# A change to a kernel

A Trainium2 kernel in Tile for eight cores. Each change is traced through the code before it is run; then its result is given, and at the end why.

## The inputs

From the reference program:

~~~python
kernel_name = 'mk_flamingo_gated_d1_seqx_r4_d9bd2f'
~~~

The reference program's inputs, by name, type and shape, before any split over the cores:

~~~text
x: bfloat16 [4, 1024, 256]
ctx_768: bfloat16 [4, 154, 192]
g_xattn: bfloat16 [1]
g_ffn: bfloat16 [1]
L0_xattn_Wq: bfloat16 [256, 1024]
L0_xattn_Wk: bfloat16 [192, 1024]
L0_xattn_Wv: bfloat16 [192, 1024]
L0_xattn_Wo: bfloat16 [1024, 256]
L0_xattn_bo: bfloat16 [256]
L0_ffn_up: bfloat16 [8, 512, 256]
L0_ffn_gate: bfloat16 [8, 512, 256]
L0_ffn_down: bfloat16 [8, 256, 512]
L0_ffn_router: bfloat16 [8, 256]
L0_ffn_w_up_s: bfloat16 [512, 256]
L0_ffn_w_gate_s: bfloat16 [512, 256]
L0_ffn_w_down_s: bfloat16 [256, 512]
~~~

## The kernel

This version passes the check below.

~~~python
import concourse.bass as bass
from concourse import mybir
from concourse.libnrt import PhysicalAddress, get_dma_mask_from_physical, logical_to_physical_core_id
from concourse.masks import make_identity
F32 = mybir.dt.float32
F16 = mybir.dt.float16
BF = mybir.dt.bfloat16
I32 = mybir.dt.int32
ACT = mybir.ActivationFunctionType
ALU = mybir.AluOpType
AX = mybir.AxisListType
EN = mybir.EngineType
PSUM = bass.MemoryType.PSUM
B4 = ("core_a", "core_b")
ALL = ("core_a", "core_b", "hbm")
NS = 1024
def input_shard_spec():
    return {
        "x": (B4, "hbm", None),
        "ctx_768": (B4, None, None),
        "L0_ffn_up": (ALL, None, None),
        "L0_ffn_gate": (ALL, None, None),
        "L0_ffn_down": (ALL, None, None),
        "L0_ffn_w_up_s": (ALL, None),
        "L0_ffn_w_gate_s": (ALL, None),
        "L0_ffn_w_down_s": (ALL, None),
    }
def send_mask(src, dst, node):
    return get_dma_mask_from_physical(logical_to_physical_core_id(src, node), logical_to_physical_core_id(dst, node))
def kernel(tc, ins, outs):
    with tc.manual_schedule(engines={EN.PE, EN.DVE, EN.Activation}):
        _body(tc, ins, outs)
def _body(tc, ins, outs):
    nc = tc.nc
    out = outs[0]
    mm = nc.tensor.matmul
    act = nc.scalar.activation
    V = nc.vector
    groups = [list(range(8))]
    sk = dict(skip_group_check=True)
    with (
        tc.tile_pool(name="cst", bufs=1) as cst,
        tc.tile_pool(name="wrk", bufs=2) as wrk,
        tc.tile_pool(name="acc", bufs=1, space=PSUM) as accp,
        tc.tile_pool(name="ps", bufs=6, space=PSUM) as psp,
    ):
        def PS(shape, dt=F32):
            return psp.tile(shape, dt, name="p1")
        att_cm = tc.tile_pool(name="att", bufs=1)
        att = att_cm.__enter__()
        xt = cst.tile([128, 4, 256], BF, name="xt")
        xsrc = ins["x"][0].rearrange("(p t) d -> p t d", t=4)
        nc.sync.dma_start(out=xt[:, 0:2, :], in_=xsrc[:, 0:2, :])
        nc.scalar.dma_start(out=xt[:, 2:4, :], in_=xsrc[:, 2:4, :])
        wk = att.tile([96, 2, 1024], BF, name="wk")
        nc.scalar.dma_start(out=wk[:], in_=ins["L0_xattn_Wk"].rearrange("(k p) n -> p k n", p=96))
        cm = att.tile([77, 2, 192], BF, name="cm")
        nc.sync.dma_start(out=cm[:], in_=ins["ctx_768"][0].rearrange("(p a) d -> p a d", a=2))
        wq = att.tile([128, 2, 1024], BF, name="wq")
        nc.sync.dma_start(out=wq[:], in_=ins["L0_xattn_Wq"].rearrange("(k p) n -> p k n", p=128))
        gld = att.tile([128, 4, 256], BF, name="gld")
        uld = att.tile([128, 4, 256], BF, name="uld")
        dld = att.tile([128, 2, 512], BF, name="dld")
        sgu = att.tile([128, 256], BF, name="sgu")
        sdl = att.tile([128, 128], BF, name="sdl")
        wv = att.tile([96, 2, 1024], BF, name="wv")
        nc.sync.dma_start(out=wv[:], in_=ins["L0_xattn_Wv"].rearrange("(k p) n -> p k n", p=96))
        nc.sync.dma_start(out=gld[:], in_=ins["L0_ffn_gate"][0].rearrange("(m p) c -> p m c", p=128))
        nc.sync.dma_start(out=uld[:], in_=ins["L0_ffn_up"][0].rearrange("(m p) c -> p m c", p=128))
        nc.sync.dma_start(out=dld[:], in_=ins["L0_ffn_down"][0].rearrange("(m p) c -> p m c", p=128))
        wo = att.tile([128, 8, 256], BF, name="wo")
        nc.sync.dma_start(out=wo[:], in_=ins["L0_xattn_Wo"].rearrange("(k p) n -> p k n", p=128))
        rt = att.tile([128, 256], BF, name="rt")
        gx = cst.tile([128, 1], BF, name="gx")
        gf = cst.tile([128, 1], BF, name="gf")
        bo = att.tile([1, 256], BF, name="bo")
        nc.scalar.preload_act_table_set("natural_log_exp_and_others")
        eps = cst.tile([128, 1], F32, name="eps")
        V.memset(eps[:], 1e-5)
        warm = att.tile([128, 512], BF, name="warm")
        V.memset(warm[:], 0.0)
        idb = cst.tile([128, 128], BF, name="idb")
        make_identity(nc, idb[:])
        nc.gpsimd.memset(rt[:], 0.0)
        nc.gpsimd.dma_start(out=rt[0:8, :], in_=ins["L0_ffn_router"][:, :])
        nc.gpsimd.dma_start(out=gx[:], in_=ins["g_xattn"][:].unsqueeze(0).partition_broadcast(128))
        nc.gpsimd.dma_start(out=gf[:], in_=ins["g_ffn"][:].unsqueeze(0).partition_broadcast(128))
        nc.gpsimd.dma_start(out=bo[:], in_=ins["L0_xattn_bo"][:].unsqueeze(0))
        idh = cst.tile([128, 128], F16, name="idh")
        def heat(n):
            wps = PS([128, 512])
            for i in range(n):
                mm(wps[:], warm[:, 0:128], warm[:], start=True, stop=True)
        heat(7)
        def layernorm(src, dst, nm, nact, between):
            mv = cst.tile([128, 4, 2], F32, name=nm + "mv")
            sts = [wrk.tile([128, 6], F32, name="%sst%d" % (nm, t)) for t in range(3)]
            ln = cst.tile([128, 4], F32, name=nm + "ln")
            rs = cst.tile([128, 4], F32, name=nm + "rs")
            sq = wrk.tile([128, 256], F32, name="sq")
            sum3 = cst.tile([128, 1], F32, name=nm + "sum")
            nm3 = cst.tile([128, 1], F32, name=nm + "nm")
            nmr = cst.tile([128, 2], F32, name=nm + "nmr")
            def rstd(a, b):
                act(ln[:, a:b], mv[:, a:b, 1], ACT.Ln, bias=eps[:])
                act(rs[:, a:b], ln[:, a:b], ACT.Exp, scale=-0.5)
            def apply(t):
                V.tensor_scalar(dst[:, t, :], src(t), mv[:, t, 0:1], rs[:, t:t + 1], op0=ALU.subtract, op1=ALU.mult)
            if nact:
                V.bn_stats(sts[2][:], src(2))
            act(sq[:], src(3), ACT.Copy, accum_out=sum3[:])
            act(nm3[:], sum3[:], ACT.Copy, scale=-1.0 / 4096)
            for t in range(2):
                V.bn_stats(sts[t][:], src(t))
            for t in range(2):
                V.bn_aggr(mv[:, t, :], sts[t][:])
            if nact == 0:
                rstd(0, 2)
                V.bn_stats(sts[2][:], src(2))
            act(sq[:], src(3), ACT.Square, scale=1.0 / 16, bias=nm3[:], accum_out=mv[:, 3, 1:2])
            V.tensor_scalar(mv[:, 3, 0:1], nm3[:], -16.0, None, op0=ALU.mult)
            V.bn_aggr(mv[:, 2, :], sts[2][:])
            rstd(2 - nact, 4)
            between()
            if nact:
                V.scalar_tensor_tensor(nmr[:], mv[:, 2:4, 0], -1.0, rs[:, 2:4], op0=ALU.mult, op1=ALU.mult)
                for t in range(2, 4):
                    act(dst[:, t, :], src(t), ACT.Identity, scale=rs[:, t:t + 1], bias=nmr[:, t - 2:t - 1])
            for t in range(4 - nact):
                apply(t)
            return rs
        def tanh_g(g, nm):
            e = cst.tile([128, 1], F32, name=nm + "e")
            act(e[:], g[:], ACT.Exp, scale=2.0)
            V.tensor_scalar(e[:], e[:], 1.0, None, op0=ALU.add)
            r = cst.tile([128, 1], F32, name=nm + "r")
            V.reciprocal(r[:], e[:])
            t = cst.tile([128, 1], F32, name=nm)
            V.tensor_scalar(t[:], r[:], -2.0, 1.0, op0=ALU.mult, op1=ALU.add)
            return t
        V.tensor_copy(idh[:], idb[:])
        xln = att.tile([128, 4, 256], F16, name="xln")
        cT = att.tile([96, 2, 154], BF, name="cT")
        def ctx_T():
            for k in range(2):
                p = PS([96, 2, 78], BF)
                for a in range(2):
                    nc.tensor.transpose(p[:, a, 0:77], cm[:, a, 96 * k:96 * k + 96], idb[0:77, 0:77])
                nc.scalar.copy(cT[:, k, :].rearrange("p (a j) -> p a j", a=2), p[:, :, 0:77])
        layernorm(lambda t: xt[:, t, :], xln, "l1", 0, ctx_T)
        KR = att.tile([128, 8, 128], F16, name="KR")
        nc.gpsimd.memset(KR[:], 0.0)
        Vm = att.tile([128, 16, 65], F16, name="Vm")
        Vr = att.tile([128, 16, 65], F16, name="Vr")
        nc.gpsimd.memset(Vm[:, :, 64:65], 1.0)
        nc.gpsimd.memset(Vr[:], 0.0)
        for q in range(4):
            nc.gpsimd.memset(Vr[32 * q:32 * q + 26, q::4, 64:65], 1.0)
        nc.gpsimd.dma_start(out=sgu[0:64, :], in_=ins["L0_ffn_w_gate_s"][:, :])
        nc.gpsimd.dma_start(out=sgu[64:128, :], in_=ins["L0_ffn_w_up_s"][:, :])
        for k in range(4):
            nc.gpsimd.dma_start(out=sdl[32 * k:32 * k + 32, :], in_=ins["L0_ffn_w_down_s"][:, 128 * k:128 * k + 128])
        def iota_f(shape, pattern, nm, dt=F32, base=0, mult=0):
            t = cst.tile(shape, dt, name=nm)
            nc.gpsimd.iota(t[:], pattern=pattern, base=base, channel_multiplier=mult,
                           allow_small_or_imprecise_dtypes=True)
            return t
        slot_i = iota_f([128, NS], [[1, NS]], "slot_i", F16)
        part_i = iota_f([128, 8], [[128, 8]], "part_i", mult=1)
        wgt_e = iota_f([128, 4, 8], [[0, 4], [-1, 8]], "wgt_e", base=8)
        thr = iota_f([128, 8, 7], [[0, 8], [64, 7]], "thr", base=64)
        doff = iota_f([128, 8], [[-64, 8]], "doff", base=448 - 1024)
        blk_i = iota_f([1, 8, 8], [[1, 8], [0, 8]], "blk_i")
        e64 = cst.tile([128, 32], F16, name="e64")
        nc.gpsimd.memset(e64[:], 0.0)
        nc.gpsimd.iota(e64[0:1, :], pattern=[[0, 4], [64, 8]], base=0, channel_multiplier=0,
                       allow_small_or_imprecise_dtypes=True)
        upper = cst.tile([128, 128], F16, name="upper")
        ones = cst.tile([128, 128], F16, name="ones")
        below = cst.tile([128, 8, 8], F32, name="below")
        nc.gpsimd.memset(ones[:], 1.0)
        nc.gpsimd.memset(below[:], 1.0)
        nc.gpsimd.affine_select(out=upper[:], in_=ones[:], pattern=[[1, 128]], compare_op=ALU.is_gt, fill=0.0,
                                base=0, channel_multiplier=-1)
        nc.gpsimd.affine_select(out=below[:], in_=below[:], pattern=[[1, 8], [-1, 8]], compare_op=ALU.is_gt, fill=0.0,
                                base=0, channel_multiplier=0)
        heat(3)
        tgx = tanh_g(gx, "tgx")
        tgf = tanh_g(gf, "tgf")
        bos = att.tile([128, 256], F16, name="bos")
        nc.gpsimd.memset(bos[:], 0.0)
        nc.gpsimd.tensor_scalar(bos[0:1, :], bo[:], tgx[0:1, :], None, op0=ALU.mult)
        KT = att.tile([128, 8, 128], F16, name="KT")
        xT = att.tile([128, 2, 512], F16, name="xT")
        pr = PS([128, 8, 26])
        def K(n):
            p = PS([128, 4, 128])
            for i in range(4):
                m = 4 * n + i
                for k in range(2):
                    w = wk[:, k, 128 * m:128 * m + 128]
                    mm(p[:, i, :], w, cT[:, k, 0:128], start=(i == 0 and k == 0), stop=k == 1, **sk)
                    mm(pr[:, m, :], w, cT[:, k, 128:154], start=(m == 0 and k == 0), stop=k == 1, **sk)
            nc.scalar.copy(KT[:, 4 * n:4 * n + 4, :], p[:])
        K(0)
        for k in range(2):
            p = PS([128, 512], F16)
            for t in range(4):
                nc.tensor.transpose(p[:, t * 128:(t + 1) * 128], xln[:, t, k * 128:(k + 1) * 128], idh[:])
            V.tensor_copy(xT[:, k, :], p[:])
        K(1)
        for hb in range(2):
            d = KR[64 * hb:64 * hb + 64, :, :]
            d = bass.AP(d.tensor, d.offset + 32 * hb, [list(d.ap[0]), [256, 4], [192, 2], [1, 26]])
            V.tensor_copy(d, pr[64 * hb:64 * hb + 64, :, :].rearrange("p (a i) j -> p a i j", i=2))
        QT = att.tile([128, 8, 512], F16, name="QT")
        O = att.tile([128, 4, 1024], F16, name="O")
        OT = att.tile([128, 8, 512], F16, name="OT")
        rcp = att.tile([128, 16, 4], F32, name="rcp")
        PT = {}
        x2p = [accp.tile([128, 2, 256], F32, name="x2p%d" % h) for h in range(2)]
        def X2(t):
            return x2p[t // 2][:, t % 2, :]
        def Q(m):
            p = PS([128, 512])
            for k in range(2):
                mm(p[:], wq[:, k, 128 * m:128 * m + 128], xT[:, k, :], start=k == 0, stop=k == 1)
            (V.tensor_copy if m in (1, 3) else nc.scalar.copy)(QT[:, m, :], p[:])
        def Sr(g):
            p = PS([128, 512])
            for i in range(2):
                mm(p[:], KR[:, 2 * g + i, :], QT[:, 2 * g + i, :], start=i == 0, stop=i == 1)
            t = wrk.tile([128, 512], BF, name="PTr")
            act(t[:], p[:], ACT.Exp, scale=0.125)
            PT[g] = [t]
        def Sm(g):
            ps = []
            for i in range(2):
                for j in range(2):
                    ps.append(PS([128, 512]))
                    r = slice(64 * j, 64 * j + 64)
                    mm(ps[-1][:], KT[r, 2 * g + i, :], QT[r, 2 * g + i, :], start=True, stop=True)
            for q in range(4):
                t = wrk.tile([128, 512], BF, name="PTm%d" % q)
                act(t[:], ps[q][:], ACT.Exp, scale=0.125)
                PT[g].append(t)
        def norm(g, t, p):
            V.tensor_tensor(O[:, t, 256 * g:256 * g + 256].rearrange("p (h d) -> p h d", d=64), p[:, :, 0:64],
                            rcp[:, 4 * g + t, :].unsqueeze(2).broadcast_to([128, 4, 64]), op=ALU.mult)
        def norm_act(g, t, p):
            for q in range(4):
                act(O[:, t, 256 * g + 64 * q:256 * g + 64 * q + 64], p[:, q, 0:64], ACT.Copy,
                    scale=rcp[:, 4 * g + t, q:q + 1])
        def AV(g, t):
            ts = slice(128 * t, 128 * t + 128)
            p = PS([128, 4, 65])
            mm(p[:], PT[g][0][:, ts], Vr[:, 4 * g:4 * g + 4, :], start=True, stop=False, **sk)
            for j in range(4):
                mm(p[:, j, :], PT[g][1 + j][:, ts], Vm[:, 4 * g + j, :], start=False, stop=j == 3, **sk)
            V.reciprocal(rcp[:, 4 * g + t, :], p[:, :, 64])
            return g, t, p
        def AVs(g):
            a = [AV(g, 0), AV(g, 1)]
            norm_act(*a[1])
            norm(*a[0])
            a += [AV(g, 2), AV(g, 3)]
            norm(*a[2])
            norm(*a[3])
        def T(m, more=None):
            p = PS([128, 512], F16)
            if more:
                more()
            for t in range(4):
                nc.tensor.transpose(p[:, 128 * t:128 * t + 128], O[:, t, 128 * m:128 * m + 128], idh[:])
            if m < 6:
                (nc.scalar.copy if m in (1, 3, 4, 5) else V.tensor_copy)(OT[:, m, :], p[:])
            else:
                nc.scalar.copy(OT[:, m, 0:256], p[:, 0:256])
                V.tensor_copy(OT[:, m, 256:512], p[:, 256:512])
        def Xin():
            for t in range(4):
                mm(X2(t), idb[:], xt[:, t, :], start=t % 2 == 0, stop=False, **sk)
                mm(X2(t), ones[:], bos[:], start=False, stop=False, **sk)
        def Wo(m):
            for t in range(4):
                mm(X2(t), OT[:, m, 128 * t:128 * t + 128], wos[:, m, :], start=False, stop=m == 7, **sk)
        def Vproj():
            p = PS([128, 4, 64])
            wvh = wv[:].rearrange("p k (g q d) -> p k g q d", q=4, d=64)
            for k in range(2):
                for q in range(4):
                    mm(p[32 * q:32 * q + 26, :, :], cT[:, k, 128:154], wvh[:, k, :, q, :], start=k == 0, stop=k == 1,
                       **sk)
            for q in range(4):
                V.tensor_copy(Vr[32 * q:32 * q + 26, q::4, 0:64], p[32 * q:32 * q + 26, :, :])
            for n in range(2):
                p = PS([128, 512])
                for k in range(2):
                    mm(p[:], cT[:, k, 0:128], wv[:, k, 512 * n:512 * n + 512], start=k == 0, stop=k == 1)
                (nc.scalar.copy if n == 0 else V.tensor_copy)(
                    Vm[:, 8 * n:8 * n + 8, 0:64], p[:].rearrange("p (h d) -> p h d", d=64))
        mineA = att.tile([128, 2432], BF, name="mineA")
        mineB = att.tile([128, 1024], BF, name="mineB")
        wA = cst.tile([128, 8, 2432], BF, name="wA")
        wB = cst.tile([128, 8, 1024], BF, name="wB")
        res = cst.tile([128, 1024], BF, name="res")
        def trGU(j):
            w = (gld, uld)[j]
            for k in range(2):
                p = PS([128, 512], BF)
                for m in range(4):
                    nc.tensor.transpose(p[:, 128 * m:128 * m + 128], w[:, m, 128 * k:128 * k + 128], idb[:])
                o = (2 * j + k) * 512
                V.tensor_copy(mineA[:, o:o + 512], p[:])
        def trS():
            p = PS([128, 384], BF)
            for k in range(2):
                nc.tensor.transpose(p[:, 128 * k:128 * k + 128], sgu[:, 128 * k:128 * k + 128], idb[:])
            nc.tensor.transpose(p[:, 256:384], sdl[:], idb[:])
            V.tensor_copy(mineA[:, 2048:2432], p[:])
        def trD():
            for hp in range(2):
                p = PS([128, 512], BF)
                for k in range(2):
                    for c in range(2):
                        nc.tensor.transpose(p[:, (2 * k + c) * 128:(2 * k + c) * 128 + 128],
                                            dld[:, c, 128 * (2 * hp + k):128 * (2 * hp + k) + 128], idb[:])
                V.tensor_copy(mineB[:, 512 * hp:512 * hp + 512], p[:])
        Q(0)
        Q(1)
        Q(2)
        trGU(0)
        Q(3)
        Sr(0)
        Sm(0)
        Vproj()
        Sr(1)
        Sm(1)
        trGU(1)
        norm(*AV(0, 0))
        trS()
        norm(*AV(0, 1))
        trD()
        with tc.collective(replica_groups=groups, shared_outs=[wA[:], wB[:]], sems=2) as cc:
            i0 = cc.remote_dma_broadcast_einops(wA[:], mineA[:], remote_sem=cc.sems[0], repeat="R p f -> S p R f")
            i1 = cc.remote_dma_broadcast_einops(wB[:], mineB[:], remote_sem=cc.sems[1], repeat="R p f -> S p R f")
            cc.wait_inc(cc.sems[0], i0, acquire=[wA[:]])
            cc.wait_inc(cc.sems[1], i1, acquire=[wB[:]])
        Q(4)
        Q(5)
        norm(*AV(0, 2))
        norm(*AV(0, 3))
        wos = att.tile([128, 8, 256], F16, name="wos")
        V.tensor_scalar(wos[:], wo[:], tgx[:], None, op0=ALU.mult)
        Sr(2)
        Sm(2)
        Xin()
        Q(6)
        Q(7)
        T(0)
        T(1)
        rT = cst.tile([128, 2, 8], BF, name="rT")
        p = PS([128, 2, 128], BF)
        for k in range(2):
            nc.tensor.transpose(p[:, k, :], rt[:, 128 * k:128 * k + 128], idb[:])
        V.tensor_copy(rT[:], p[:, :, 0:8])
        AVs(1)
        Sr(3)
        Sm(3)
        Wo(0)
        Wo(1)
        T(2)
        T(3)
        AVs(2)
        Wo(2)
        Wo(3)
        AVs(3)
        T(4)
        T(5)
        good = att.tile([128, 2, 64], F16, name="good")
        for i, (lim, op) in enumerate(((1e30, ALU.is_lt), (1e-30, ALU.is_gt))):
            nc.gpsimd.tensor_scalar(good[:, i, :], rcp[:].rearrange("p a b -> p (a b)"), lim, None, op0=op)
        Prz = att.tile([128, 128], BF, name="Prz")
        nc.gpsimd.memset(Prz[:], 0.0)
        wS = cst.tile([128, 4, 512], BF, name="wS")
        for j in range(2):
            nc.gpsimd.tensor_copy(wS[:, 2 * j:2 * j + 2, :].rearrange("p k (r f) -> p k r f", f=64),
                                  wA[:, :, 2048:2304].rearrange("p r (k j f) -> p j k r f", k=2, j=2)[:, j])
        T(6)
        Wo(4)
        ngood = cst.tile([1, 1], F32, name="ngood")
        badi = cst.tile([1, 1], I32, name="badi")
        def count():
            p = PS([128, 128])
            mm(p[:], ones[:], good[:].rearrange("p a b -> p (a b)"), start=True, stop=True)
            V.tensor_reduce(ngood[:], p[0:1, :], axis=AX.X, op=ALU.add)
            V.tensor_scalar(badi[:], ngood[:], 16383.5, None, op0=ALU.is_lt)
        T(7, count)
        for m in (5, 6, 7):
            Wo(m)
        _, bad = nc.values_load_multi_w_load_instructions(
            badi[0:1, 0:1], engines=[EN.PE, EN.DVE, EN.Activation, EN.Pool, EN.SP], min_val=0, max_val=1,
            skip_runtime_bounds_check_because="result of a comparison")
        with tc.If(bad[0] > 0, preferred_fallthrough_block=False):
            Kb = att.tile([128, 2, 2, 154], F16, name="Kb")
            Qg = att.tile([128, 2, 512], F16, name="Qg")
            Vg = att.tile([128, 2, 4, 64], F16, name="Vg")
            V.memset(Kb[:], 0.0)
            with tc.For_i(0, 4) as gi:
                V.tensor_copy(Qg[:], QT[:, bass.ds(gi * 2, 2), :])
                for i in range(2):
                    for j in range(2):
                        r, c = slice(64 * j, 64 * j + 64), 64 * i + 32 * j
                        V.tensor_copy(Kb[r, i:i + 1, j, 0:128], KT[r, bass.ds(gi * 2 + i, 1), :])
                        V.tensor_copy(Kb[r, i:i + 1, j, 128:154], KR[r, bass.ds(gi * 2 + i, 1), c:c + 26])
                V.tensor_copy(Vg[:, 0, :, :], Vm[:, bass.ds(gi * 4, 4), 0:64])
                V.tensor_copy(Vg[:, 1, :, :], Vr[:, bass.ds(gi * 4, 4), 0:64])
                sPTm = att.tile([128, 4, 512], BF, name="sPTm")
                sPTr = att.tile([128, 512], BF, name="sPTr")
                for t in range(4):
                    ts = slice(128 * t, 128 * t + 128)
                    d = att.tile([128, 2, 2, 154], F32, name="sd")
                    mx1 = wrk.tile([128, 2, 2], F32, name="smx1")
                    for i in range(2):
                        ps = PS([128, 2, 154])
                        mm(ps[:], Qg[:, i, ts], Kb[:, i, :, :], start=True, stop=True)
                        V.tensor_reduce(mx1[:, i, :], ps[:], axis=AX.X, op=ALU.max)
                        V.tensor_tensor(d[:, i, :, :], ps[:], mx1[:, i, :].unsqueeze(2).broadcast_to([128, 2, 154]),
                                        op=ALU.subtract)
                    act(d[:], d[:], ACT.Exp, scale=0.125)
                    sm = wrk.tile([128, 2, 2], F32, name="ssm")
                    V.tensor_reduce(sm[:], d[:], axis=AX.X, op=ALU.add)
                    V.reciprocal(sm[:], sm[:])
                    Pm = att.tile([128, 2, 2, 128], BF, name="sPm")
                    V.tensor_tensor(Pm[:], d[:, :, :, 0:128], sm[:].unsqueeze(3).broadcast_to([128, 2, 2, 128]),
                                    op=ALU.mult)
                    V.tensor_tensor(Prz[:].rearrange("p (i j c) -> p i j c", i=2, j=2)[:, :, :, 0:26],
                                    d[:, :, :, 128:154], sm[:].unsqueeze(3).broadcast_to([128, 2, 2, 26]), op=ALU.mult)
                    p = PS([128, 4, 128], BF)
                    for q in range(4):
                        nc.tensor.transpose(p[:, q, :], Pm[:, q // 2, q % 2, :], idb[:])
                    V.tensor_copy(sPTm[:, :, ts], p[:])
                    p = PS([128, 128], BF)
                    nc.tensor.transpose(p[:], Prz[:], idb[:])
                    V.tensor_copy(sPTr[:, ts], p[:])
                for i in range(2):
                    p = PS([128, 512])
                    for j in range(2):
                        h = 2 * i + j
                        mm(p[64 * j:64 * j + 64, :], Vg[:, 1, h, :], sPTr[:], start=True, stop=False, **sk)
                        mm(p[64 * j:64 * j + 64, :], Vg[:, 0, h, :], sPTm[:, h, :], start=False, stop=True, **sk)
                    V.tensor_copy(OT[:, bass.ds(gi * 2 + i, 1), :].rearrange("p a f -> p (a f)"), p[:])
            Xin()
            for m in range(8):
                Wo(m)
        xl2 = cst.tile([128, 4, 256], F16, name="xl2")
        x2T = cst.tile([128, 2, 512], F16, name="x2T")
        heat(7)
        rs2 = layernorm(X2, xl2, "l2", 2, lambda: None)
        att_cm.__exit__(None, None, None)
        ffn_cm = tc.tile_pool(name="ffn", bufs=1, reuse_waits="tile")
        ffn = ffn_cm.__enter__()
        og = ffn.tile([128, 8, 1024], BF, name="og")
        lg = PS([128, 4, 8])
        hS = ffn.tile([128, 4, 512], BF, name="hS")
        def tr2(h):
            p = PS([128, 2, 256], F16)
            for k in range(2):
                for i in range(2):
                    nc.tensor.transpose(p[:, k, 128 * i:128 * i + 128], xl2[:, 2 * h + i, 128 * k:128 * k + 128], idh[:])
            V.tensor_copy(x2T[:, :, 256 * h:256 * h + 256], p[:])
        def logits(h):
            for t in (2 * h, 2 * h + 1):
                for k in range(2):
                    mm(lg[:, t, :], x2T[:, k, 128 * t:128 * t + 128], rT[:, k, :], start=(t == 0 and k == 0),
                       stop=k == 1, **sk)
        def shared_ug(m, more=None):
            ps = []
            for j in range(2):
                p = PS([128, 512])
                for k in range(2):
                    mm(p[:], wS[:, 2 * j + k, 128 * m:128 * m + 128], x2T[:, k, :], start=k == 0, stop=k == 1)
                ps.append(p)
                if more and j == 0:
                    more()
            sg = wrk.tile([128, 512], BF, name="sgs")
            act(sg[:], ps[0][:], ACT.Silu)
            su = wrk.tile([128, 512], F32, name="sus")
            act(su[:], ps[1][:], ACT.Copy, scale=tgf[:])
            nc.gpsimd.tensor_tensor(hS[:, m, :], sg[:], su[:], op=ALU.mult)
        heat(2)
        tr2(0)
        tr2(1)
        dum = cst.tile([128, 1], F32, name="dum")
        act(dum[:], rs2[:, 3:4], ACT.Silu)
        heat(2)
        logits(0)
        logits(1)
        shared_ug(0)
        mx = cst.tile([128, 4], F32, name="mx")
        V.tensor_reduce(mx[:], lg[:], axis=AX.X, op=ALU.max)
        key = cst.tile([128, 4, 8], F32, name="key")
        V.tensor_tensor(key[:], lg[:], mx[:].unsqueeze(2).broadcast_to([128, 4, 8]), op=ALU.is_equal)
        V.tensor_tensor(key[:], key[:], wgt_e[:], op=ALU.mult)
        km = cst.tile([128, 4], F32, name="km")
        V.tensor_reduce(km[:], key[:], axis=AX.X, op=ALU.max)
        oh = cst.tile([128, 4, 8], F16, name="oh")
        V.tensor_tensor(oh[:], wgt_e[:], km[:].unsqueeze(2).broadcast_to([128, 4, 8]), op=ALU.is_equal)
        rk = PS([128, 2, 5, 8])
        def ranks():
            mm(rk[:, :, 0:4, :], upper[:], oh[:].unsqueeze(1).broadcast_to([128, 2, 4, 8]), start=True, stop=False,
               **sk)
            for t in range(4):
                mm(rk[:, :, t + 1:5, :], ones[:],
                   oh[:, t, :].unsqueeze(1).unsqueeze(1).broadcast_to([128, 2, 4 - t, 8]),
                   start=False, stop=False, **sk)
            mm(rk[:, 1, 0:4, :].rearrange("p t e -> p (t e)"), ones[:], e64[:], start=False, stop=True, **sk)
        shared_ug(1, ranks)
        rk0 = rk[:, 0, 0:4, :]
        rk1 = rk[:, 1, 0:4, :]
        gm = cst.tile([128, 4, 8], F32, name="gm")
        V.tensor_scalar(gm[:], rk0, 64.0, 1024.0, op0=ALU.is_ge, op1=ALU.mult)
        p1 = cst.tile([128, 4, 8], F32, name="pp1")
        V.tensor_tensor(p1[:], gm[:], rk1, op=ALU.add)
        V.tensor_tensor(p1[:], p1[:], oh[:], op=ALU.mult)
        pos0 = cst.tile([128, 4], F32, name="pos0")
        V.tensor_reduce(pos0[:], p1[:], axis=AX.X, op=ALU.add)
        perm = ffn.tile([128, 4, NS], F16, name="perm")
        for t in range(4):
            V.tensor_scalar(perm[:, t, 0:512], slot_i[:, 0:512], pos0[:, t:t + 1], None, op0=ALU.is_equal)
        gt = cst.tile([128, 8, 7], F32, name="gt")
        V.tensor_tensor(gt[:], rk[:, 0, 4, :].unsqueeze(2).broadcast_to([128, 8, 7]), thr[:], op=ALU.is_gt)
        nblk = cst.tile([128, 8], F32, name="nblk")
        V.tensor_reduce(nblk[:], gt[:], axis=AX.X, op=ALU.add)
        bm = cst.tile([128, 8, 8], F32, name="bm")
        V.tensor_tensor(bm[:], below[:], nblk[:].unsqueeze(1).broadcast_to([128, 8, 8]), op=ALU.mult)
        gmo = cst.tile([128, 4, 8], F32, name="gmo")
        V.scalar_tensor_tensor(gmo[:], rk0, 64.0, oh[:], op0=ALU.is_ge, op1=ALU.mult)
        base = cst.tile([128, 8], F32, name="base")
        V.tensor_reduce(base[:], bm[:], axis=AX.X, op=ALU.add)
        bo8 = cst.tile([128, 8], F32, name="bo8")
        V.scalar_tensor_tensor(bo8[:], base[:], 64.0, doff[:], op0=ALU.mult, op1=ALU.add)
        p3 = cst.tile([128, 4, 8], F32, name="pp3")
        V.tensor_tensor(p3[:], gmo[:], bo8[:].unsqueeze(1).broadcast_to([128, 4, 8]), op=ALU.mult)
        pos1 = cst.tile([128, 4], F32, name="pos1")
        V.tensor_reduce(pos1[:], p3[:], axis=AX.X, op=ALU.add)
        pos = cst.tile([128, 4], F32, name="pos")
        V.tensor_tensor(pos[:], pos0[:], pos1[:], op=ALU.add)
        end = cst.tile([1, 8], F32, name="end")
        V.tensor_tensor(end[:], base[0:1, :], nblk[0:1, :], op=ALU.add)
        le = cst.tile([1, 8, 8], F32, name="le")
        V.tensor_tensor(le[:], end[:].unsqueeze(1).broadcast_to([1, 8, 8]), blk_i[:], op=ALU.is_le)
        eid = cst.tile([1, 8], F32, name="eid")
        V.tensor_reduce(eid[:], le[:], axis=AX.X, op=ALU.add)
        reg = cst.tile([1, 9], I32, name="reg")
        V.tensor_scalar(reg[:, 0:8], eid[:], 7.0, None, op0=ALU.min)
        V.tensor_copy(reg[:, 8:9], end[:, 7:8])
        dg = ffn.tile([128, 4, 128], F16, name="dg")
        for t in range(4):
            V.tensor_scalar(dg[:, t, :], idh[:], pos[:, t:t + 1], None, op0=ALU.mult)
        for t in range(4):
            V.tensor_scalar(perm[:, t, 512:1024], slot_i[:, 512:1024], pos[:, t:t + 1], None, op0=ALU.is_equal)
        _, eids = nc.values_load_multi_w_load_instructions(
            reg[0:1, 0:8], engines=[EN.SP, EN.Pool], min_val=0, max_val=7,
            skip_runtime_bounds_check_because="clamped to 0..7 when computed")
        wX = ffn.tile([128, 6, 3072], BF, name="wX")
        def copy_weights(c, eng):
            f = nc.gpsimd.tensor_copy if eng == 0 else nc.sync.dma_start
            f(wX[:, c % 6:c % 6 + 1, 0:2048], wA[:, bass.ds(eids[c], 1), 0:2048])
            f(wX[:, c % 6:c % 6 + 1, 2048:3072], wB[:, bass.ds(eids[c], 1), :])
        for c in range(5):
            copy_weights(c, c % 3)
        shared_ug(2)
        xs = ffn.tile([128, 2, NS], F16, name="xs")
        ys = ffn.tile([128, 8, 256], BF, name="ys")
        posr = ffn.tile([128, 512], F16, name="posr")
        permT = ffn.tile([128, 8, 512], BF, name="permT")
        def gather(a, b):
            for k in range(2):
                p = PS([128, b - a])
                for t in range(4):
                    mm(p[:], xl2[:, t, 128 * k:128 * k + 128], perm[:, t, a:b], start=t == 0, stop=t == 3)
                (nc.scalar.copy if k == 0 or a < 512 else V.tensor_copy)(xs[:, k, a:b], p[:])
        def pair_ug(s, w1, half=range(2)):
            hs = []
            for i in half:
                c = 128 * s + 64 * i
                p = PS([128, 2, 4, 64])
                for j in range(2):
                    for m in range(4):
                        for k in range(2):
                            mm(p[:, j, m, :], w1(i, (2 * j + k) * 512 + 128 * m), xs[:, k, c:c + 64],
                               start=(j == 0 and m == 0 and k == 0), stop=k == 1, **sk)
                sg = wrk.tile([128, 4, 64], BF, name="sg%d" % i)
                act(sg[:], p[:, 0], ACT.Silu)
                hT = ffn.tile([128, 4, 64], BF, name="hT%d%d" % (i, s % 4))
                V.tensor_tensor(hT[:], sg[:], p[:, 1], op=ALU.mult)
                hs.append(hT)
            return hs
        def pair_down(s, hs, w2, half=range(2)):
            p = PS([128, 256])
            for k in range(4):
                for i in half:
                    mm(p[64 * i:64 * i + 64, :], hs[i - half[0]][:, k, :], w2(i, 256 * k), start=k == 0, stop=k == 3,
                       **sk)
            r = slice(64 * half[0], 64 * half[-1] + 64)
            if s % 2:
                V.tensor_scalar(ys[r, s, :], p[r, :], tgf[r, :], None, op0=ALU.mult)
            else:
                act(ys[r, s, :], p[r, :], ACT.Copy, scale=tgf[r, :])
        def w1(s):
            if s < 4:
                return lambda i, o: wA[:, 2 * s + i, o:o + 128]
            return lambda i, o: wX[:, (2 * s + i - 8) % 6, o:o + 128]
        def w2(s):
            if s < 4:
                return lambda i, o: wB[:, 2 * s + i, o:o + 256]
            return lambda i, o: wX[:, (2 * s + i - 8) % 6, 2048 + o:2048 + o + 256]
        def scatter(s, t):
            mm(X2(t), permT[:, s, 128 * t:128 * t + 128], ys[:, s, :], start=False, stop=False, **sk)
        gather(0, 256)
        shared_ug(3)
        gather(256, 512)
        _, nbs = nc.values_load_multi_w_load_instructions(
            reg[0:1, 8:9], engines=[EN.PE, EN.DVE, EN.Activation, EN.SP], min_val=0, max_val=7,
            skip_runtime_bounds_check_because="at most 7 blocks of 64 beyond the first of 512 tokens")
        def mk_permT(s):
            V.tensor_scalar(permT[:, s, :], posr[:], part_i[:, s:s + 1], None, op0=ALU.is_equal)
        def shared_down(t):
            for k in range(4):
                mm(X2(t), hS[:, k, 128 * t:128 * t + 128], wA[:, :, 2304 + 32 * k:2336 + 32 * k],
                   start=False, stop=False, **sk)
        lo, hi = range(1), range(1, 2)
        nc.gpsimd.memset(ys[64:128, 6, :], 0.0)
        hs = {}
        for s in range(6):
            if s == 3:
                gather(512, 832)
            hs[s] = pair_ug(s, w1(s))
            if s == 1:
                p = PS([128, 512])
                mm(p[:], ones[:], dg[:].rearrange("p t f -> p (t f)"), start=True, stop=True)
                nc.scalar.copy(posr[:], p[:])
            if s == 3:
                for c in range(3):
                    pair_down(c, hs[c], w2(c))
            if s > 1:
                mk_permT(s - 2)
        hs[6] = pair_ug(6, w1(6), lo)
        for c in range(3, 6):
            pair_down(c, hs[c], w2(c))
            mk_permT(c + 1)
        pair_down(6, hs[6], w2(6), lo)
        with tc.If(nbs[0] > 5, preferred_fallthrough_block=False):
            for c in range(5, 8):
                copy_weights(c, 1)
            gather(832, 1024)
            mk_permT(7)
            hb = pair_ug(6, w1(6), hi)
            hs[7] = pair_ug(7, w1(7))
            pair_down(6, hb, w2(6), hi)
            pair_down(7, hs[7], w2(7))
            for t in range(4):
                scatter(7, t)
        order = (0, 2, 1, 3)
        for t in order:
            shared_down(t)
            for s in range(7):
                scatter(s, t)
            (V.tensor_copy if t < 2 else nc.scalar.copy)(res[:, 256 * t:256 * t + 256], X2(t))
        of = out[:, :, :].flatten().rearrange("(r p t f) -> p r t f", r=8, p=128, t=4)
        ogt = og[:].rearrange("p r (t f) -> p r t f", t=4)
        with tc.collective(replica_groups=groups, shared_outs=[og[:]], sems=4) as cc:
            for arm in tc.SwitchCoreId([EN.Pool], n=128):
                rank = arm.logical % 8
                if rank == 0:
                    cc.wait_entry_barrier(synchronizes=[og[:]])
                    total = 0
                    for r in range(1, 8):
                        total += bin(send_mask(arm.logical + r, arm.logical, arm.node_id_4)).count("1")
                    for t in order:
                        cc.wait_inc(cc.sems[t], total, acquire=[ogt[:, :, t, :]])
                else:
                    to = PhysicalAddress.from_phys(logical_to_physical_core_id(arm.logical - rank, arm.node_id_4),
                                                   node_id=arm.node_id_4)
                    for t in order:
                        cc.remote_dma(ogt[:, rank, t, :], res[:, 256 * t:256 * t + 256], remote_sem=cc.sems[t],
                                      pid=to.pnc, routing_id=to.rid,
                                      dma_engine_mask=send_mask(arm.logical, arm.logical - rank, arm.node_id_4))
        pid = nc.sync.partition_id()
        with tc.If(pid < 1):
            for t in order:
                nc.sync.dma_start(out=of[:, 0, t, :], in_=res[:, 256 * t:256 * t + 256])
                nc.sync.dma_start(out=of[:, 1:8, t, :], in_=ogt[:, 1:8, t, :])
        ffn_cm.__exit__(None, None, None)
~~~

## The check

Each version is built for the chip and then run in the instruction-level simulator with its race detector on. The run must end, and the outputs must be finite and agree with the reference within bounds. A version can fail by a data race, a semaphore race, a deadlock, NaN or inf, wrong values, a read of memory that it has not written, or a refusal by the build. The simulator fills memory that was never written with NaN and refuses most reads of bytes that still belong to an earlier tile. Tile gives a tile its slot at its first write; tiles of one tag take their slots in the order in which the code first writes them, while other ready work may be reordered; a deadlock over slots is found when the kernel is built.

## Change 1, to the kernel above

~~~diff
--- before.py
+++ after.py
@@ -60,7 +60,7 @@
         nc.sync.dma_start(out=wq[:], in_=ins["L0_xattn_Wq"].rearrange("(k p) n -> p k n", p=128))
         gld = att.tile([128, 4, 256], BF, name="gld")
         uld = att.tile([128, 4, 256], BF, name="uld")
-        dld = att.tile([128, 2, 512], BF, name="dld")
+        dld = cst.tile([128, 2, 512], BF, name="dld")
         sgu = att.tile([128, 256], BF, name="sgu")
         sdl = att.tile([128, 128], BF, name="sdl")
         wv = att.tile([96, 2, 1024], BF, name="wv")
@@ -140,22 +140,23 @@
             return t
         V.tensor_copy(idh[:], idb[:])
         xln = att.tile([128, 4, 256], F16, name="xln")
-        cT = att.tile([96, 2, 154], BF, name="cT")
+        cT = att.tile([96, 2, 160], BF, name="cT")
+        nc.gpsimd.memset(cT[:, :, 154:160], 0.0)
         def ctx_T():
             for k in range(2):
                 p = PS([96, 2, 78], BF)
                 for a in range(2):
                     nc.tensor.transpose(p[:, a, 0:77], cm[:, a, 96 * k:96 * k + 96], idb[0:77, 0:77])
-                nc.scalar.copy(cT[:, k, :].rearrange("p (a j) -> p a j", a=2), p[:, :, 0:77])
+                nc.scalar.copy(cT[:, k, 0:154].rearrange("p (a j) -> p a j", a=2), p[:, :, 0:77])
         layernorm(lambda t: xt[:, t, :], xln, "l1", 0, ctx_T)
-        KR = att.tile([128, 8, 128], F16, name="KR")
+        KR = att.tile([128, 8, 32], F16, name="KR")
         nc.gpsimd.memset(KR[:], 0.0)
         Vm = att.tile([128, 16, 65], F16, name="Vm")
-        Vr = att.tile([128, 16, 65], F16, name="Vr")
+        Vr = att.tile([128, 4, 65], F16, name="Vr")
         nc.gpsimd.memset(Vm[:, :, 64:65], 1.0)
         nc.gpsimd.memset(Vr[:], 0.0)
         for q in range(4):
-            nc.gpsimd.memset(Vr[32 * q:32 * q + 26, q::4, 64:65], 1.0)
+            nc.gpsimd.memset(Vr[32 * q:32 * q + 26, :, 64:65], 1.0)
         nc.gpsimd.dma_start(out=sgu[0:64, :], in_=ins["L0_ffn_w_gate_s"][:, :])
         nc.gpsimd.dma_start(out=sgu[64:128, :], in_=ins["L0_ffn_w_up_s"][:, :])
         for k in range(4):
@@ -185,11 +186,6 @@
         nc.gpsimd.affine_select(out=below[:], in_=below[:], pattern=[[1, 8], [-1, 8]], compare_op=ALU.is_gt, fill=0.0,
                                 base=0, channel_multiplier=0)
         heat(3)
-        tgx = tanh_g(gx, "tgx")
-        tgf = tanh_g(gf, "tgf")
-        bos = att.tile([128, 256], F16, name="bos")
-        nc.gpsimd.memset(bos[:], 0.0)
-        nc.gpsimd.tensor_scalar(bos[0:1, :], bo[:], tgx[0:1, :], None, op0=ALU.mult)
         KT = att.tile([128, 8, 128], F16, name="KT")
         xT = att.tile([128, 2, 512], F16, name="xT")
         pr = PS([128, 8, 26])
@@ -209,10 +205,7 @@
                 nc.tensor.transpose(p[:, t * 128:(t + 1) * 128], xln[:, t, k * 128:(k + 1) * 128], idh[:])
             V.tensor_copy(xT[:, k, :], p[:])
         K(1)
-        for hb in range(2):
-            d = KR[64 * hb:64 * hb + 64, :, :]
-            d = bass.AP(d.tensor, d.offset + 32 * hb, [list(d.ap[0]), [256, 4], [192, 2], [1, 26]])
-            V.tensor_copy(d, pr[64 * hb:64 * hb + 64, :, :].rearrange("p (a i) j -> p a i j", i=2))
+        V.tensor_copy(KR[:, :, 0:26], pr[:])
         QT = att.tile([128, 8, 512], F16, name="QT")
         O = att.tile([128, 4, 1024], F16, name="O")
         OT = att.tile([128, 8, 512], F16, name="OT")
@@ -229,7 +222,9 @@
         def Sr(g):
             p = PS([128, 512])
             for i in range(2):
-                mm(p[:], KR[:, 2 * g + i, :], QT[:, 2 * g + i, :], start=i == 0, stop=i == 1)
+                for j in range(2):
+                    r, h = slice(64 * j, 64 * j + 64), 2 * i + j
+                    mm(p[32 * h:32 * h + 32, :], KR[r, 2 * g + i, :], QT[r, 2 * g + i, :], start=True, stop=True, **sk)
             t = wrk.tile([128, 512], BF, name="PTr")
             act(t[:], p[:], ACT.Exp, scale=0.125)
             PT[g] = [t]
@@ -251,21 +246,29 @@
             for q in range(4):
                 act(O[:, t, 256 * g + 64 * q:256 * g + 64 * q + 64], p[:, q, 0:64], ACT.Copy,
                     scale=rcp[:, 4 * g + t, q:q + 1])
-        def AV(g, t):
-            ts = slice(128 * t, 128 * t + 128)
-            p = PS([128, 4, 65])
-            mm(p[:], PT[g][0][:, ts], Vr[:, 4 * g:4 * g + 4, :], start=True, stop=False, **sk)
-            for j in range(4):
-                mm(p[:, j, :], PT[g][1 + j][:, ts], Vm[:, 4 * g + j, :], start=False, stop=j == 3, **sk)
-            V.reciprocal(rcp[:, 4 * g + t, :], p[:, :, 64])
-            return g, t, p
-        def AVs(g):
-            a = [AV(g, 0), AV(g, 1)]
-            norm_act(*a[1])
-            norm(*a[0])
-            a += [AV(g, 2), AV(g, 3)]
-            norm(*a[2])
-            norm(*a[3])
+        def AVs(g, t_act=None):
+            ps = [PS([128, 4, 65]) for t in range(4)]
+            for r in range(4):
+                for q in range(4):
+                    t = (q + r) % 4
+                    qs = slice(32 * q, 32 * q + 32)
+                    mm(ps[t][:, q, :], PT[g][0][qs, 128 * t:128 * t + 128], Vr[qs, g, :], start=r == 0, stop=False,
+                       **sk)
+            todo = []
+            for t in range(4):
+                p = ps[t]
+                for j in range(4):
+                    mm(p[:, j, :], PT[g][1 + j][:, 128 * t:128 * t + 128], Vm[:, 4 * g + j, :], start=False,
+                       stop=j == 3, **sk)
+                V.reciprocal(rcp[:, 4 * g + t, :], p[:, :, 64])
+                if t == t_act:
+                    norm_act(g, t, p)
+                else:
+                    todo.append((g, t, p))
+                if t and todo:
+                    norm(*todo.pop(0))
+            for a in todo:
+                norm(*a)
         def T(m, more=None):
             p = PS([128, 512], F16)
             if more:
@@ -289,10 +292,9 @@
             wvh = wv[:].rearrange("p k (g q d) -> p k g q d", q=4, d=64)
             for k in range(2):
                 for q in range(4):
-                    mm(p[32 * q:32 * q + 26, :, :], cT[:, k, 128:154], wvh[:, k, :, q, :], start=k == 0, stop=k == 1,
+                    mm(p[32 * q:32 * q + 32, :, :], cT[:, k, 128:160], wvh[:, k, :, q, :], start=k == 0, stop=k == 1,
                        **sk)
-            for q in range(4):
-                V.tensor_copy(Vr[32 * q:32 * q + 26, q::4, 0:64], p[32 * q:32 * q + 26, :, :])
+            V.tensor_copy(Vr[:, :, 0:64], p[:])
             for n in range(2):
                 p = PS([128, 512])
                 for k in range(2):
@@ -300,7 +302,7 @@
                 (nc.scalar.copy if n == 0 else V.tensor_copy)(
                     Vm[:, 8 * n:8 * n + 8, 0:64], p[:].rearrange("p (h d) -> p h d", d=64))
         mineA = att.tile([128, 2432], BF, name="mineA")
-        mineB = att.tile([128, 1024], BF, name="mineB")
+        mineB = cst.tile([128, 1024], BF, name="mineB")
         wA = cst.tile([128, 8, 2432], BF, name="wA")
         wB = cst.tile([128, 8, 1024], BF, name="wB")
         res = cst.tile([128, 1024], BF, name="res")
@@ -319,13 +321,15 @@
             nc.tensor.transpose(p[:, 256:384], sdl[:], idb[:])
             V.tensor_copy(mineA[:, 2048:2432], p[:])
         def trD():
+            ps = []
             for hp in range(2):
                 p = PS([128, 512], BF)
                 for k in range(2):
                     for c in range(2):
                         nc.tensor.transpose(p[:, (2 * k + c) * 128:(2 * k + c) * 128 + 128],
                                             dld[:, c, 128 * (2 * hp + k):128 * (2 * hp + k) + 128], idb[:])
-                V.tensor_copy(mineB[:, 512 * hp:512 * hp + 512], p[:])
+                ps.append(p)
+            return ps
         Q(0)
         Q(1)
         Q(2)
@@ -334,27 +338,26 @@
         Sr(0)
         Sm(0)
         Vproj()
+        tgx = tanh_g(gx, "tgx")
+        tgf = tanh_g(gf, "tgf")
+        bos = att.tile([128, 256], F16, name="bos")
+        nc.gpsimd.memset(bos[:], 0.0)
+        nc.gpsimd.tensor_scalar(bos[0:1, :], bo[:], tgx[0:1, :], None, op0=ALU.mult)
         Sr(1)
         Sm(1)
         trGU(1)
-        norm(*AV(0, 0))
+        AVs(0)
         trS()
-        norm(*AV(0, 1))
-        trD()
-        with tc.collective(replica_groups=groups, shared_outs=[wA[:], wB[:]], sems=2) as cc:
+        with tc.collective(replica_groups=groups, shared_outs=[wA[:]], sems=1) as cc:
             i0 = cc.remote_dma_broadcast_einops(wA[:], mineA[:], remote_sem=cc.sems[0], repeat="R p f -> S p R f")
-            i1 = cc.remote_dma_broadcast_einops(wB[:], mineB[:], remote_sem=cc.sems[1], repeat="R p f -> S p R f")
             cc.wait_inc(cc.sems[0], i0, acquire=[wA[:]])
-            cc.wait_inc(cc.sems[1], i1, acquire=[wB[:]])
         Q(4)
         Q(5)
-        norm(*AV(0, 2))
-        norm(*AV(0, 3))
         wos = att.tile([128, 8, 256], F16, name="wos")
         V.tensor_scalar(wos[:], wo[:], tgx[:], None, op0=ALU.mult)
+        Xin()
         Sr(2)
         Sm(2)
-        Xin()
         Q(6)
         Q(7)
         T(0)
@@ -364,19 +367,19 @@
         for k in range(2):
             nc.tensor.transpose(p[:, k, :], rt[:, 128 * k:128 * k + 128], idb[:])
         V.tensor_copy(rT[:], p[:, :, 0:8])
-        AVs(1)
+        AVs(1, 1)
+        Wo(0)
         Sr(3)
         Sm(3)
-        Wo(0)
         Wo(1)
         T(2)
         T(3)
-        AVs(2)
+        AVs(2, 1)
         Wo(2)
-        Wo(3)
-        AVs(3)
+        AVs(3, 1)
         T(4)
         T(5)
+        Wo(3)
         good = att.tile([128, 2, 64], F16, name="good")
         for i, (lim, op) in enumerate(((1e30, ALU.is_lt), (1e-30, ALU.is_gt))):
             nc.gpsimd.tensor_scalar(good[:, i, :], rcp[:].rearrange("p a b -> p (a b)"), lim, None, op0=op)
@@ -406,15 +409,18 @@
             Qg = att.tile([128, 2, 512], F16, name="Qg")
             Vg = att.tile([128, 2, 4, 64], F16, name="Vg")
             V.memset(Kb[:], 0.0)
+            V.memset(Vg[:], 0.0)
             with tc.For_i(0, 4) as gi:
                 V.tensor_copy(Qg[:], QT[:, bass.ds(gi * 2, 2), :])
                 for i in range(2):
                     for j in range(2):
-                        r, c = slice(64 * j, 64 * j + 64), 64 * i + 32 * j
+                        r = slice(64 * j, 64 * j + 64)
                         V.tensor_copy(Kb[r, i:i + 1, j, 0:128], KT[r, bass.ds(gi * 2 + i, 1), :])
-                        V.tensor_copy(Kb[r, i:i + 1, j, 128:154], KR[r, bass.ds(gi * 2 + i, 1), c:c + 26])
+                        V.tensor_copy(Kb[r, i:i + 1, j, 128:154], KR[r, bass.ds(gi * 2 + i, 1), 0:26])
                 V.tensor_copy(Vg[:, 0, :, :], Vm[:, bass.ds(gi * 4, 4), 0:64])
-                V.tensor_copy(Vg[:, 1, :, :], Vr[:, bass.ds(gi * 4, 4), 0:64])
+                for q in range(4):
+                    qs = slice(32 * q, 32 * q + 32)
+                    V.tensor_copy(Vg[qs, 1, q:q + 1, :], Vr[qs, bass.ds(gi, 1), 0:64])
                 sPTm = att.tile([128, 4, 512], BF, name="sPTm")
                 sPTr = att.tile([128, 512], BF, name="sPTr")
                 for t in range(4):
@@ -455,8 +461,15 @@
                 Wo(m)
         xl2 = cst.tile([128, 4, 256], F16, name="xl2")
         x2T = cst.tile([128, 2, 512], F16, name="x2T")
-        heat(7)
+        heat(3)
+        pd = trD()
+        heat(4)
         rs2 = layernorm(X2, xl2, "l2", 2, lambda: None)
+        for hp in range(2):
+            nc.scalar.copy(mineB[:, 512 * hp:512 * hp + 512], pd[hp][:])
+        with tc.collective(replica_groups=groups, shared_outs=[wB[:]], sems=1) as cc:
+            i1 = cc.remote_dma_broadcast_einops(wB[:], mineB[:], remote_sem=cc.sems[0], repeat="R p f -> S p R f")
+            cc.wait_inc(cc.sems[0], i1, acquire=[wB[:]])
         att_cm.__exit__(None, None, None)
         ffn_cm = tc.tile_pool(name="ffn", bufs=1, reuse_waits="tile")
         ffn = ffn_cm.__enter__()
@@ -526,8 +539,9 @@
         pos0 = cst.tile([128, 4], F32, name="pos0")
         V.tensor_reduce(pos0[:], p1[:], axis=AX.X, op=ALU.add)
         perm = ffn.tile([128, 4, NS], F16, name="perm")
-        for t in range(4):
-            V.tensor_scalar(perm[:, t, 0:512], slot_i[:, 0:512], pos0[:, t:t + 1], None, op0=ALU.is_equal)
+        for a in (0, 256):
+            for t in range(4):
+                V.tensor_scalar(perm[:, t, a:a + 256], slot_i[:, a:a + 256], pos0[:, t:t + 1], None, op0=ALU.is_equal)
         gt = cst.tile([128, 8, 7], F32, name="gt")
         V.tensor_tensor(gt[:], rk[:, 0, 4, :].unsqueeze(2).broadcast_to([128, 8, 7]), thr[:], op=ALU.is_gt)
         nblk = cst.tile([128, 8], F32, name="nblk")
~~~

### Trace

1. The hunks, in the diff's order.
- `dld` moves from pool `att` to `cst`.
- `cT` widens to 160 columns, with a Pool memset of 154:160. `KR` shrinks to [128,8,32] and `Vr` to [128,4,65].
- `tgx`, `tgf` and `bos` move to after `Vproj()`.
- The `KR` fill becomes one copy from `pr`.
- `Sr` becomes four 64-row, 32-column matmuls into one bank.
- `AV`/`AVs` become one function holding four "p1" tiles, with 32-row matmuls in a rotation.
- `Vproj` writes 32 partitions per q and copies once. `mineB` moves to `cst`.
- `trD` returns two PSUM tiles. The single collective loses `wB`, which gets its own later.
- `Xin`, `Wo(0)` and `Wo(3)` move.
- The fallback adapts to the new `KR` and `Vr`, with a memset of `Vg`.
- `heat(7)` becomes 3 + `trD` + 4, and the `perm` loop is split by 256 columns.

2. `cT`. Does `Vproj` read columns nobody wrote? `cT[:, k, 128:160]` covers 128..153 from `ctx_T` (`cT[:, k, 0:154]`, 2 x 77) and 154..159 from `nc.gpsimd.memset(cT[:, :, 154:160], 0.0)`. The memset is traced before the read and Tile orders Pool against PE. K still reads 0:128 and 128:154. Closed.

3. `Vr`. For q, `p[32q:32q+32]` gets K=96 matmuls with M=32. `start=k == 0` clears only quadrant q of the bank, as the Trainium skill's PSUM page measures, so the four k=0/k=1 chains coexist. Rows 26..31 come out 0 from the zero columns. `V.tensor_copy(Vr[:, :, 0:64], p[:])` has shapes [128,4,64] on both sides, all written. Column 64 keeps 1.0 in rows 0..25 of each quadrant and 0 in rows 26..31. `wvh[:, k, :, q, :]` puts head 4g+q at rows 32q.., slot g.

4. `KR`. `pr` is [128,8,26] and the copy fills `KR[:, :, 0:26]`; 26..31 stay 0 from the memset. Partitions 64j.. of column m hold head 2m+j.

5. `Sr(g)`. h=0: rows 0-63, output 0..31. h=1: rows 64-127, output 32..63. h=2: rows 0-63, output 64..95. h=3: rows 64-127, output 96..127. Head = 4g+2i+j, which matches `Vr[32h.., g]`. All 128 output partitions are written before the Exp. Each start clears its own quadrant and nothing accumulates later. Is it a collision, since two row tiles write one bank? The PSUM page's measured error is for one bank x quadrant; here each matmul has its own quadrant. A stricter vendor sentence forbids different row tiles in one bank, but the quadrant measurements run clean for engine pairs. Not a demonstrated fault; a small doubt stays. Start partitions 0, 64 (rows) and 0/32/64/96 (columns) are legal tile positions.

6. Pad scores. Rows 26..31 of each quadrant score 0, Exp gives 1, and `Vr` holds 0 there including column 64. Neither numerator nor denominator changes.

7. `AVs`, flags. r=0: q=0 writes ps[0] column block 0, q=1 ps[1] block 1, q=2 ps[2] block 2, q=3 ps[3] block 3, all with start. r=1: q=0 to ps[1] block 0, q=1 to ps[2] block 1, q=2 to ps[3] block 2, q=3 to ps[0] block 3, no start. r=3: q=0 to ps[3], q=1 to ps[0], q=2 to ps[1], q=3 to ps[2]. Each bank sees start exactly once, on its first write, and its other three blocks find clear bits and overwrite. The later `Vm` matmuls then add on every block j. The bank is 4 x 65 x 4 = 1040 bytes, so it fits.

8. `AVs`, row tiles in one bank. Within a round the four row tiles hit four banks. Across rounds, bank 1 is written by row tile 1 (r=0) and then by row tile 0 (r=1, q=0), with q=2 and q=3 issued between. Could they overlap? Row tile 0's r=1 matmul must first follow row tile 0's own r=0 stream of 65 columns, and the language says queue order is not enough across row tiles. On the packing figures (about 4 ns between starts, 27 ns of streaming) a tail of a few ns could overlap; on the 25 ns start floor of the TensorE page it could not. With a fresh stationary load per matmul the spacing is larger. The printed lines do not force an overlap; this remains the main open risk, class B. The `Vm` matmuls use all 128 rows and cannot run beside a row tile.

9. Slots of tag "p1", six. First writes in `AVs` go ps[0], ps[1], ps[2], ps[3], the order of the calls. Before `AVs(0)` come Sr(1), Sm(1) (5 tiles) and trGU(1) (2). Their readers on ACT and DVE precede any reader of `AVs` and need nothing from it. Four live tiles fit. `T(7, count)` holds two. Closed.

10. `PTr`/`PTm` with two slots: PT[2] is first written after `AVs(0)`, PT[3] after `AVs(1)`. PE's last read of the older tile precedes in program order. No cycle.

11. The `todo` list. `AVs(0)`: t=1 pops 0, t=2 pops 1, t=3 pops 2, the end does 3. With `t_act=1`: t=1 runs `norm_act`, then pops 0; t=2 pops 2; t=3 pops 3. Every O[:, t] is normalised once, after its `rcp`.

12. Moved names. `tgx` is defined before `wos`; `bos` before `Xin()`; `tgf` before `shared_ug`. The T and Wo order: Wo(0) follows T(0), Wo(3) follows T(3), and `Wo(7)` alone has stop. `x2p` is in `accp`, so `Xin` moving takes no "p1" slot.

13. Fallback. `Vg[:, 1]` is zeroed once, then `Vg[qs, 1, q:q+1, :]` takes [32,1,64] from `Vr[qs, bass.ds(gi, 1), 0:64]`; other quadrants stay 0 on every trip. `sPTr` holds head h at rows 32h.., so a 128-row product with `Vg[:, 1, h, :]` picks only head h. `Kb` reads `KR[r, .., 0:26]` with the same heads as before.

14. `trD` after the If. Two tiles are written between heat(3) and heat(4): four slots in all. The ACT copies come after `layernorm`, which takes no "p1" tile, so later `lg` and `tr2` tiles can wait for them without a cycle. ACT reading BF from PSUM is legal. `dld` was loaded at the start, and `mineB` is fully written (0:512, 512:1024) before the broadcast.

15. Second collective. Does anything read `wB` too early? The first reader is `copy_weights` via `wB[:, bass.ds(...)]`, traced after `acquire=[wB[:]]`; `w2` later still. Nobody writes `wB` locally, and each wait uses its own collective's `cc.sems[0]` with its own count `i0` or `i1`. Can Pool hang there? Peers send once their ACT copies are done, and those do not wait on anything Pool does after the wait. `wA` readers (`wS`) follow the first collective. How the collective guards entry is not printed; `shared_outs` names the buffer as in the first.

16. Space. `cst` gains 4096 B, `att` loses more than that. `cst` about 76 KiB, `wrk` about 21, `ffn` about 86: far below 208 KiB.

17. `perm` split: a=0 and a=256 cover 0:512 for each t before `gather(0, 256)`. Closed.

18. Weighing. No certain fault was found in values, flags, slots or unwritten reads. The riskiest new access is the 32-row matmul sequence into `ps[t]`, and `t = (q + r) % 4` keeps neighbouring row tiles in different banks; the shared bank in `Sr` is split by quadrant. The forecast is a pass, with a PSUM bank conflict as the leading alternative.

Verdict before the run: it passes the check (chance of passing: 73 in 100).

### Result

The version failed with a data race.

~~~text
concourse.bass_interp.WorkerRaceCondition: Worker process crashed during simulation: 1 (exit code 1), 2 (exit code 1), 3 (exit code 1), 4 (exit code 1), 5 (exit code 1), 6 (exit code 1), 7 (exit code 1), 8 (exit code 1)
Worker 1 raised bass_rust.PsumBankConflict: PSUM bank conflict (core 0): PE WRITE(p1_427) and the earlier PE WRITE(p1_427) both use PSUM bank 3, partitions 0-31, and nothing orders them: the earlier instruction is PE instruction #216 and engine PE is only synchronized with PE instructions through #212. PSUM collision: two Tensor Engine matmuls from different row tiles (stationary operands at SBUF partitions 32 and 0, tiling mode 32x128) write the same PSUM bank quadrant (partitions 0-127 and 0-127) without ordering. The PE array runs different row tiles of one tiling mode concurrently; on trn2 [cut]
Prior Instruction I-431 :  PE Matmult wait:S[Pool_88]>=9 out=[dt.float32@p1_427_set+65:[[260, 128], [1, 65]]] in=[dt.float16@Vr_203_set+8320:[[260, 32], [1, 65]], dt.bfloat16@PTr_338_set+16512:[[512, 32], [1, 128]]] start_tensor_calc=True stop_tensor_calc=False tile_size=(32, 128) tile_position=(32, 0) ldweights=False  layer=timed_kernel
Current Instruction I-434 :  PE Matmult out=[dt.float32@p1_427_set:[[260, 128], [1, 65]]] in=[dt.float16@Vr_203_set:[[260, 32], [1, 65]], dt.bfloat16@PTr_338_set+128:[[512, 32], [1, 128]]] start_tensor_calc=False stop_tensor_calc=False tile_size=(32, 128) tile_position=(0, 0) ldweights=False  layer=timed_kernel
Prior Instruction Traceback:
File "kernel.py", line 32, in kernel
_body(tc, ins, outs)
File "kernel.py", line 349, in _body
AVs(0)
File "kernel.py", line 255, in AVs
mm(ps[t][:, q, :], PT[g][0][qs, 128 * t:128 * t + 128], Vr[qs, g, :], start=r == 0, stop=False,
~~~

## Trying a fix

Step 8 left this open. In AVs(0), `p1_427` is `ps[1]`: prior I-431 is r=0, q=1 (row tile 32, column offset 65), current I-434 is r=1, q=0 (row tile 0). Queue order does not separate them; each row tile needs its own bank, hence one tile per head.

~~~diff
--- before.py
+++ after.py
@@ -240,31 +240,30 @@
                 act(t[:], ps[q][:], ACT.Exp, scale=0.125)
                 PT[g].append(t)
-        def norm(g, t, p):
-            V.tensor_tensor(O[:, t, 256 * g:256 * g + 256].rearrange("p (h d) -> p h d", d=64), p[:, :, 0:64],
-                            rcp[:, 4 * g + t, :].unsqueeze(2).broadcast_to([128, 4, 64]), op=ALU.mult)
-        def norm_act(g, t, p):
-            for q in range(4):
-                act(O[:, t, 256 * g + 64 * q:256 * g + 64 * q + 64], p[:, q, 0:64], ACT.Copy,
+        def norm(g, q, p):
+            V.tensor_tensor(O[:, :, 256 * g + 64 * q:256 * g + 64 * q + 64], p[:, :, 0:64],
+                            rcp[:, 4 * g:4 * g + 4, q].unsqueeze(2).broadcast_to([128, 4, 64]), op=ALU.mult)
+        def norm_act(g, q, p):
+            for t in range(4):
+                act(O[:, t, 256 * g + 64 * q:256 * g + 64 * q + 64], p[:, t, 0:64], ACT.Copy,
                     scale=rcp[:, 4 * g + t, q:q + 1])
-        def AVs(g, t_act=None):
-            ps = [PS([128, 4, 65]) for t in range(4)]
-            for r in range(4):
+        def AVs(g, q_act=None):
+            ps = [PS([128, 4, 65]) for q in range(4)]
+            for t in range(4):
                 for q in range(4):
-                    t = (q + r) % 4
                     qs = slice(32 * q, 32 * q + 32)
-                    mm(ps[t][:, q, :], PT[g][0][qs, 128 * t:128 * t + 128], Vr[qs, g, :], start=r == 0, stop=False,
+                    mm(ps[q][:, t, :], PT[g][0][qs, 128 * t:128 * t + 128], Vr[qs, g, :], start=t == 0, stop=False,
                        **sk)
             todo = []
-            for t in range(4):
-                p = ps[t]
-                for j in range(4):
-                    mm(p[:, j, :], PT[g][1 + j][:, 128 * t:128 * t + 128], Vm[:, 4 * g + j, :], start=False,
-                       stop=j == 3, **sk)
-                V.reciprocal(rcp[:, 4 * g + t, :], p[:, :, 64])
-                if t == t_act:
-                    norm_act(g, t, p)
+            for q in range(4):
+                p = ps[q]
+                for t in range(4):
+                    mm(p[:, t, :], PT[g][1 + q][:, 128 * t:128 * t + 128], Vm[:, 4 * g + q, :], start=False,
+                       stop=t == 3, **sk)
+                V.reciprocal(rcp[:, 4 * g:4 * g + 4, q], p[:, :, 64])
+                if q == q_act:
+                    norm_act(g, q, p)
                 else:
-                    todo.append((g, t, p))
-                if t and todo:
+                    todo.append((g, q, p))
+                if q and todo:
                     norm(*todo.pop(0))
             for a in todo:
~~~

Row tile q now writes only `ps[q]`, so the four concurrent row tiles use four banks. One start per bank clears it, and the other three t blocks overwrite before the `Vm` sums add. Tile count, sizes and first-write order are unchanged; `rcp` and `O` are still filled completely. The remaining risks are the 128-row `Vm` matmul following a 32-row tile in its bank, and a fault in the later code, such as the second collective, that the early stop hid. Chance of passing: 82 in 100.

The patched version passed the check.

The pass confirms that one bank per head removes the conflict between row tiles, and that the 128-row `Vm` matmuls may follow; the patched version was not run on a chip. It cures the fault and keeps four row tiles side by side, giving up only the rotation and the per-t normalisation. "each row tile needs its own bank" is too strong: a wait between them would also do. `Sr` still shares a bank across quadrants.

## Why change 1 failed

The rule that decides the case is on the Trainium skill's PSUM page: different row tiles may not write one PSUM bank at the same time, and software has to order them. Disjoint columns do not help.

Before the change, `AV` used only 128-row matmuls, so its bank saw no row tiles.

The hazard is real on a chip: the page measured error 1004 from four fp32 columns per matmul, and 65 are written here. Whether these two streams overlap was not run.

The trace in hindsight. Step 8 named the very pair, "bank 1 is written by row tile 1 (r=0) and then by row tile 0 (r=1, q=0)", and then set it aside with "The printed lines do not force an overlap". It let two matmuls issued between, plus a timing estimate, stand in for ordering, although the same step says queue order is not enough across row tiles. That rule already decided the case: the detector asks for an ordering, and the loop has no wait between r=0 and r=1. The estimate was not safe either, since by the step's own packing figures a tail of a few ns could overlap.

Step 18 repeated the error: `(q + r) % 4` separates row tiles only within a round.

Step 5's doubt about `Sr` stays in the patched version. The detector accepts its distinct quadrants, while the vendor sentence on the PSUM page is stricter; for a chip this is not run.

To carry over. When a matmul is split into row tiles, list for each PSUM bank which row tiles write the same quadrants over the whole loop, not per round; two different ones of one tiling mode without a wait or an explicit drain between are a conflict, whatever columns they use and however many matmuls of that mode are issued between.
